# A change to a kernel

A Trainium2 kernel in raw Bass. Each change is traced through the code before it is run; then its result is given, and at the end why.

## The inputs

From the reference program:

~~~python
kernel_name = 'mk_xattn_ffn_d1_seqx_r4_061e3f'
~~~

The reference program's inputs, by name, type and shape:

~~~text
x: float32 [16, 100, 512]
ctx_2048: float32 [16, 361, 512]
itok_BxS_0_1023: int32 [16, 100]
L0_xattn_W_kvc: float32 [512, 128]
L0_xattn_W_dq: float32 [512, 192]
L0_xattn_W_uq: float32 [192, 2048]
L0_xattn_W_qr: float32 [192, 1024]
L0_xattn_W_uk: float32 [128, 2048]
L0_xattn_W_kr: float32 [128, 64]
L0_xattn_W_uv: float32 [128, 2048]
L0_xattn_W_o: float32 [2048, 512]
L0_ffn_gate_w: float32 [1408, 512]
L0_ffn_up_w: float32 [1408, 512]
L0_ffn_down_w: float32 [512, 1408]
L0_ffn_gate_s: float32 [1408]
L0_ffn_up_s: float32 [1408]
L0_ffn_down_s: float32 [512]
~~~

## The kernel

This version passes the check below. Parts that the changes do not touch are left out, as marked.

~~~python
from contextlib import ExitStack
import numpy as np
import concourse.bass as bass
from concourse import mybir
F32 = mybir.dt.float32
F32R = mybir.dt.float32r
I32 = mybir.dt.int32
U16 = mybir.dt.uint16
BF16 = mybir.dt.bfloat16
ALU = mybir.AluOpType
ACT = mybir.ActivationFunctionType
AX = mybir.AxisListType
P = 128
NB, LQ, LK, D = 16, 100, 361, 512
H, HD, R = 16, 128, 64
# ... lines 16 to 22 left out
KC = D // P
TOK = NB * LQ
GQ = 7
GK = GQ * WIN
HALF = P // 2
GR = P
GROUPS = 3
GSTART = (0, 13, 26)
STEP = 40
STEPS = 8
TB = STEP * STEPS
BLOCKS = TOK // TB
BG = STEPS * GROUPS
ALLG = BLOCKS * BG
PERIOD = 5
HH = H // 2
SR = GQ * HH
# ... lines 40 to 45 stand in the diff
SLOTS = STEPS
FAR = -2.0 ** 127
SPOTS = 2 * (GQ + 1)
MEANS = WIN
FIRST_ROW = LOOKBACK
FIRST_SEQS = (TB + LQ - 1) // LQ
WTOK = 2 * GQ * GROUPS
WSTEPS = 3
WROWS = WSTEPS * WTOK
# ... lines 55 to 61 stand in the diff
class Count:
    def __init__(self, per):
        self.per = per
    def __call__(self, b, k):
        return b * self.per + k
def build(nc, a):
    with ExitStack() as whole:
        def sb(name, shape, dt=F32, stack=whole):
            return stack.enter_context(nc.sbuf_tensor(name, shape, dt))
        def sem(name):
            return whole.enter_context(nc.semaphore(name))
        table = nc.dram_tensor("kv_table", [FIRST_ROW + NB * TROWS, ROW], F32, kind="Internal").ap()
# ... lines 74 to 88 stand in the diff
        low_flag = sb("low_flag", [1, 1], I32)
        qc = Compressed(sem, four, ps)
# ... lines 91 to 103 stand in the diff
            ("wl_hi", [P, H, P], F32R), ("wl_lo", [P, H, P], F32R), ("wl_2", [P, H, P], F32R),
            ("wr_hi", [P, H, R], F32R), ("wr_lo", [P, H, R], F32R), ("wr_2", [P, H, R], F32R),
            ("wdq", [P, KC, 2 * P], F32),
            ("mask", [P, GK], F32), ("other", [P, P], BF16), ("blocks", [P, GROUPS * GK], BF16),
            ("edge", [P, TOK // STEP, SPOTS], BF16),
            ("cosq", [GR, PERIOD * GROUPS, R // 2], F32),
            ("sinq", [GR, PERIOD * GROUPS, R], F32), ("idx_all", [WROWS, BLOCKS * WSETS], I32),
        ):
            w[name] = sb(name, shape, dt)
        fetch = Fetch(sb, sem)
        with ExitStack() as ctx:
# ... lines 115 to 123 stand in the diff
        self.landed = [sem(f"key_rows_in{i}") for i in range(WSETS)]
        self.written = [sem(f"tab_out{i}") for i in range(2)]
    def start(self, pool, table, k, idx):
# ... lines 127 to 131 left out
class Compressed:
    def __init__(self, sem, four, ps):
        self.ps, self.hi, self.lo = ps, (four[:, 0, :], four[:, 2, :]), (four[:, 1, :], four[:, 3, :])
        self.mm, self.hi_ok, self.lo_ok = (sem(f"qc_{s}") for s in ("mm", "hi_ok", "lo_ok"))
        self.c2 = Count(2)
    def make(self, pe, b, m, w, rowsT, ln):
        pe.wait_ge(ln.hi_ok, Count(NLT)(b, NLT))
# ... lines 139 to 142 left out
    def high(self, act, b):
        for m in range(2):
            act.wait_ge(self.mm, self.c2(b, m + 1))
            act.activation(self.hi[m], self.ps[:, m, 0:TB], ACT.Copy).then_inc(self.hi_ok, 1)
    def low(self, dve, b):
        for m in range(2):
            dve.wait_ge(self.hi_ok, self.c2(b, m + 1))
            dve.tensor_tensor(self.lo[m], self.ps[:, m, 0:TB], self.hi[m].bitcast(F32),
                              ALU.subtract).then_inc(self.lo_ok, 1)
class Setup:
    def __init__(self, mm, v_mm, l_lo, v_lo, r_lo, tab_sum, tab_done, front_in, const_in, edge_ok):
        self.mm, self.v_mm, self.l_lo, self.v_lo, self.r_lo = mm, v_mm, l_lo, v_lo, r_lo
        self.tab_sum, self.tab_done = tab_sum, tab_done
        self.front_in, self.const_in, self.edge_ok = front_in, const_in, edge_ok
def build_setup(nc, block, sem, a, w, ps, ident, table, rows, rowsT, four, ln, qc, fetch):
    with ExitStack() as ctx:
        def sb(name, shape, dt=F32, stack=ctx):
            return stack.enter_context(nc.sbuf_tensor(name, shape, dt))
        RAWS, HEADS = 4, 3
        UQ, UK, UV, QR, WO = 0, 2 * P, 3 * P, 4 * P, 5 * P
        HW = WO + D
        with ExitStack() as plain:
            raw = [sb(f"ctx_raw{i}", [P, KC, TROWS], F32, plain) for i in range(RAWS)]
        lo = [sb(f"ctx_lo{i}", [P, KC, TROWS], F32R) for i in range(RAWS)]
        hi = [sb("ctx_hi0", [P, KC, TROWS], F32R)]
# ... lines 168 to 170 left out
        part = [sb(f"tab_part{i}", [P, KT, ROW]) for i in range(2)]
# ... lines 172 to 198 left out
        pad, sums, mean, ctx_hi, ctx_lo = (sem(s) for s in ("pad", "sums", "mean", "ctx_hi", "ctx_lo"))
# ... lines 200 to 204 left out
        chain, x_in, front_in = sem("index_chain"), sem("first_rows_in"), sem("front_rows")
# ... lines 206 to 210 left out
        def _(sp):
            def load_ctx(n):
# ... lines 213 to 215 left out
                sp.dma_start(raw[i][:, :, 0:LK], a["ctxT"][n]).then_inc(ctx_in[i], 16)
# ... lines 217 to 230 left out
            for dst, name in ((segw[:, :], "segw"), (base[:, :], "row_base"), (segm, "segm"), (edge_of[:, :], "edge_of")):
                sp.dma_start(dst, a[name]).then_inc(seg_in, 16)
            sp.dma_start(other32[:, :], a["other"]).then_inc(mask_in, 16)
# ... lines 234 to 240 stand in the diff
                load_head(n)
        @block.gpsimd
        def _(pool):
# ... lines 244 to 251 left out
            def constants_in():
                pool.dma_start(ident[:, :], a["ident"]).then_inc(const_in, 16)
# ... lines 254 to 257 left out
            def rope(n):
                t = tab[n % 2]
                pool.wait_ge(tab_sum, n + 1)
                for hf in range(2):
                    pool.tensor_tensor(rc[:, :, 32 * hf:32 * hf + 32], t[:, :, KVC + 32 * hf:KVC + 32 * hf + 32],
                                       cosk[:, :, :], ALU.mult).then_inc(rope_c, 1)
                    pool.tensor_tensor(rs[:, :, 32 * hf:32 * hf + 32],
                                       t[:, :, KVC + 32 - 32 * hf:KVC + 64 - 32 * hf],
                                       sink[:, :, 32 * hf:32 * hf + 32], ALU.mult).then_inc(rope_s, 1)
                pool.wait_ge(rope_c, 2 * n + 2)
                pool.wait_ge(rope_s, 2 * n + 2)
                pool.tensor_tensor(t[:, :, KVC:ROW], rc[:, :, :], rs[:, :, :], ALU.add).then_inc(tab_done, 1)
                pool.wait_ge(tab_done, n + 1)
                pool.dma_start(table_rows[n], t[:, :, :]).then_inc(tab_out[n % 2], 16)
            def first_rows(k):
                pool.tensor_tensor(done_mark[0:WROWS, k:k + 1], ident[0:WROWS, 0:1], ident[0:WROWS, 0:1],
                                   ALU.add).then_inc(early_ok, 1)
# ... lines 275 to 397 left out
                dve.tensor_tensor(w["wvo_lo"][:, n, :], ps[:, 7, :], w["wvo_hi"][:, n, :].bitcast(F32),
                                  ALU.subtract).then_inc(v_lo, 1)
# ... lines 400 to 419 left out
        def _(pe):
# ... lines 421 to 465 left out
            ln.turn(pe, 0, 2, (0, 1))
            ln.turn(pe, 0, 3, (0, 1))
            weights(NB - 1)
            for m in range(2):
# ... lines 470 to 482 stand in the diff
        self.read = self.hi_ok if t_lo is None else self.lo_ok
        self.c4, self.c1 = Count(NLT), Count(1)
    def stats(self, dve, b, t):
        dve.bn_stats(self.st[:, t, :], self.rows[:, t, :]).then_inc(self.stats_ok, 1)
    def variance(self, dve, b):
        dve.wait_ge(self.stats_ok, self.c4(b, NLT))
        dve.memset(self.power[:, :], -0.5).then_inc(self.power_ok, 1)
        for t in range(NLT):
            dve.bn_aggr(self.mv[:, t, :], self.st[:, t, :]).then_inc(self.aggr_ok, 1)
        dve.wait_ge(self.aggr_ok, self.c4(b, NLT))
        dve.tensor_scalar(self.var[:, :], self.mv[:, :, 1], EPS, None, ALU.add).then_inc(self.var_ok, 1)
    def root(self, pool, b):
        pool.wait_ge(self.power_ok, self.c1(b, 1))
        pool.wait_ge(self.var_ok, self.c1(b, 1))
        pool.tensor_tensor(self.rstd[:, :], self.var[:, :], self.power[:, :], ALU.pow).then_inc(self.rstd_ok, 1)
    def normalise(self, dve, b, t):
        dve.wait_ge(self.rstd_ok, self.c1(b, 1))
        dve.tensor_scalar(self.rows[:, t, :], self.rows[:, t, :], self.mv[:, t, 0:1],
                          self.rstd[:, t:t + 1], ALU.subtract, ALU.mult).then_inc(self.norm_ok, 1)
    def turn(self, pe, b, t, banks):
        pe.wait_ge(self.norm_ok, self.c4(b, t + 1))
# ... lines 504 to 520 stand in the diff
        if n == 0:
            dve.wait_ge(x_in, 16 * loads)
        if n < NLT:
            self.stats(dve, b, n)
        elif n == NLT:
            self.variance(dve, b)
# ... lines 527 to 548 stand in the diff
            sp.wait_ge(self.stored[i], b * 32 + 16 * (t // 2))
        sp.dma_start(self.rows[i][:, :], self._tile(self.src, b, t)).then_inc(self.loaded[i], 16)
    def store(self, sp, b, t):
        sp.wait_ge(self.summed, Count(NLT)(b, t + 1))
        sp.dma_start(self._tile(self.dst, b, t), self.rows[t % 2][:, :]).then_inc(self.stored[t % 2], 16)
    def start(self, sp, b, fresh=False):
        self.load(sp, b, 0, fresh)
        self.load(sp, b, 1, fresh)
    def rest(self, sp, b):
        for t in range(0, NLT, 2):
            self.store(sp, b, t)
            self.store(sp, b, t + 1)
            if t + 2 < NLT:
                self.load(sp, b, t + 2)
                self.load(sp, b, t + 3)
    def add(self, dve, b, t, done, bank):
        i = t % 2
        dve.wait_ge(self.loaded[i], b * 32 + 16 * (t // 2) + 16)
        dve.wait_ge(done, Count(NLT)(b, t + 1))
        dve.tensor_tensor(self.rows[i][:, :], bank, self.rows[i][:, :], ALU.add).then_inc(self.summed, 1)
# ... lines 569 to 575 stand in the diff
    def sem(name):
        return ctx.enter_context(nc.semaphore(name))
    E = 2 * GROUPS
    sides = (slice(0, HALF), slice(HALF, P))
# ... lines 580 to 597 left out
    with ExitStack() as s2:
        oT = sb("oT", [P, KC, TB], stack=s2)
    ctx.enter_context(nc.sbuf_tensor("shared_space", [P, 2 * E * GK + 2 * GROUPS * SK + 32], F32))
# ... lines 601 to 605 left out
    mx = sb("score_max", [P, E])
    sd = [sb(f"score_shift{i}", [P, E, WIN]) for i in range(2)]
    ex = [sb(f"score_exp{i}", [P, E, WIN]) for i in range(2)]
# ... lines 609 to 618 stand in the diff
    gath = [sem(f"gathered{i}") for i in range(SLOTS)]
    tr_mm, tr_ev = sem("tr_mm"), sem("tr_ev")
    t_mm, t_ev, s_mm, s_red, mask_ok, s_max, s_sub, s_exp, s_sum, s_inv, s_pn, pf_ok = (
        sem(s) for s in ("t_mm", "t_ev", "s_mm", "s_red", "mask_ok", "s_max", "s_sub", "s_exp",
                         "s_sum", "s_inv", "s_pn", "pf_ok"))
    p_mm, p_ev, av_mm, lat_ev = (sem(s) for s in ("p_mm", "p_ev", "av_mm", "lat_ev"))
    oh_ok, ol_ok, oh_mm, o_mm, oT_act, oT_dve, bt_mm = (
        sem(s) for s in ("oh_ok", "ol_ok", "oh_mm", "o_mm", "oT_act", "oT_dve", "bt_mm"))
    c1, c2, c4, c8, c16, c12, c24 = (Count(n) for n in (1, 2, NLT, STEPS, 16, 12, 24))
# ... lines 628 to 631 left out
    q_out = [("lat", h) for h in range(H)] + [("rope", h) for h in range(HH)]
# ... lines 633 to 647 left out
    def turn_back(pe, b):
# ... lines 649 to 655 left out
    def add_back(dve, b, t):
# ... lines 657 to 659 left out
    def join_bits(eng, c, done):
        eng.wait_ge(ffn_in[c], 16)
        k = len(ACT_PARTS) + DVE_PARTS.index(c)
        eng.tensor_reduce(low_mass[:, k:k + 1], low_halves(c), AX.X, ALU.max).then_inc(done, 1)
    def sum_halves(act, c):
        k = ACT_PARTS.index(c)
        act.wait_ge(ffn_in[c], 16)
        if k:
            act.wait_ge(bits_act, k)
        act.activation(halves[:, :], low_halves(c), ACT.Copy, accum_out=low_mass[:, k:k + 1]).then_inc(bits_act, 1)
    @block.sync
    def _(sp):
        def body(b, first, last):
            if first:
                sp.wait_ge(setup.mm, NB - 3)
                spread(0, 0, True)
                spread(0, 1, True)
                sp.wait_ge(setup.mm, NB - 2)
                spread(0, 2, True)
                sp.wait_ge(setup.mm, NB - 1)
                sp.wait_ge(setup.front_in, 16)
                for out in fetch.written:
                    sp.wait_ge(out, 16)
                for side in range(2):
                    lone = side * HALF + GK
                    sp.dma_start(kvg[lone:lone + 1, :, :, :].rearrange("p s g r -> p (s g r)"),
# ... lines 686 to 697 stand in the diff
            res.start(sp, b, fresh=first)
            if first:
                for s in range(WSTEPS, STEPS):
                    spread(0, s, True)
            if not last:
                for s in range(STEPS):
                    spread(b + 1, s, False)
# ... lines 705 to 719 left out
    def _(pool):
        def gather(b, k):
            if k == 2:
                for s in range(WSTEPS):
# ... lines 724 to 729 stand in the diff
        def mask_block(b, first):
            if not first:
                pool.wait_ge(s_mm, c16(b - 1, 16))
            pool.tensor_tensor(
# ... lines 734 to 736 left out
                .to_broadcast([P, STEPS, SPOTS, HH]), ALU.add).then_inc(mask_ok, 1)
        def rotate(b, s, first):
# ... lines 739 to 753 left out
            pool.wait_ge(rot_cs, c24(b, 3 * s + 3))
            pool.tensor_tensor(rot[s % 2][:, :, :, :], rc[:, :, :].unsqueeze(2).to_broadcast([GR, GROUPS, 2, R]),
                              rs[:, :, :].unsqueeze(2).to_broadcast([GR, GROUPS, 2, R]), ALU.add).then_inc(rot_ok, 1)
        def body(b, first, last):
            if first:
                pool.wait_ge(setup.const_in, 80)
                pool.wait_ge(setup.edge_ok, 1)
                pool.wait_ge(setup.r_lo, 2 * NB)
                load_index(0)
                mask_block(0, True)
                pool.wait_ge(lone_in, 32)
                for i in range(2):
                    pool.wait_ge(fetch.written[i], 16 * (NB // 2))
                rotate(0, 0, True)
                rotate(0, 1, True)
                gather(0, 2)
                for s in range(2, STEPS):
                    rotate(0, s, True)
            else:
                for s in range(2):
                    rotate(b, s, False)
# ... lines 775 to 780 stand in the diff
                gather(b + 1, 0)
                gather(b + 1, 1)
                ln.root(pool, b + 1)
                gather(b + 1, 2)
# ... lines 785 to 792 stand in the diff
            kind, h = q_out[o]
            if 4 <= o < 20:
# ... lines 795 to 801 left out
            for n in some:
                wt, xs = parts[n]
                last = pe.matmul(ps[:, q_bank(o), 0:TB], w[wt][:, hs, :].rearrange("p h c -> p (h c)"), xs[:, :],
                                 start=(n == 0), stop=(n == 4))
            if n == 4:
                last.then_inc(q_mm, 1)
# ... lines 808 to 826 left out
        def mask_and_rope(b, s):
            if s == 0:
                pe.wait_ge(mask_ok, c1(b, 1))
# ... lines 830 to 841 left out
        def latent(b, s):
            pe.wait_ge(t_ev, c8(b, s + 1))
            for e in range(2):
                for g in range(GROUPS):
                    for side in range(2):
                        last = pe.matmul(out(e, g, side),
                                         q_lat[:, e, queries(s, g, side), :].rearrange("p q i -> p (q i)"),
                                         ktn[s % 2][:, keys(g, side)], start=False, stop=(g == GROUPS - 1),
                                         skip_group_check=True)
                last.then_inc(s_mm, 1)
        def turn_probs(b, s):
# ... lines 853 to 856 left out
            for g in range(GROUPS):
                for e in range(2):
                    for side in range(2):
                        lo = side * HALF
# ... lines 861 to 874 left out
        def body(b, first, last_block):
# ... lines 876 to 936 left out
            for h in range(H):
                pe.wait_ge(oh_ok, c16(b, h + 1))
                for m in range(KC):
                    cols = slice(m * P, (m + 1) * P)
# ... lines 941 to 951 left out
    def _(act):
# ... lines 953 to 963 left out
        def take_probs(b, s):
            act.wait_ge(p_mm, c8(b, s + 1))
            for side in range(2):
                act.activation(pt[s % 2][side * HALF:side * HALF + GK, :], ps[0:GK, 4 + side, 0:GROUPS * SK],
                               ACT.Copy).then_inc(p_ev, 1)
        def take_values(b, s):
            act.wait_ge(av_mm, c8(b, s + 1))
            for side in range(2):
                if side:
                    act.wait_ge(lat_ev, c16(b, 2 * s + 1))
                act.activation(
                    side_tokens(s, side), ps[:, 6 + side, 0:GROUPS * SK].rearrange("p (g e r) -> p g e r", g=GROUPS, e=2),
                    ACT.Copy).then_inc(lat_ev, 1)
        def high_latent(b, h):
            if h >= RING:
                act.wait_ge(oh_mm, c16(b, h - RING + 1))
                act.wait_ge(ol_ok, c16(b, h - RING + 1))
            act.activation(o_hi[h % RING], q_lat[:, h % 2, :, h // 2], ACT.Copy).then_inc(oh_ok, 1)
        def body(b, first, last):
            if first:
                act.wait_ge(setup.tab_done, NB)
                act.wait_ge(setup.front_in, 16)
                act.wait_ge(setup.r_lo, 2 * NB - 2)
            for o in range(0, len(q_out), 2):
# ... lines 988 to 990 left out
                act.wait_ge(q_mm, c24(b, o + 1))
                act.activation(q_dst(o), ps[:, q_bank(o), 0:TB], ACT.Copy).then_inc(q_act, 1)
# ... lines 993 to 1020 left out
            if not last:
                qc.high(act, b + 1)
            if last:
# ... lines 1024 to 1031 stand in the diff
        unrolled(act, body)
    @block.vector
    def _(dve):
        def window(b, s):
            for e in range(2):
                dve.wait_ge(s_mm, c16(b, 2 * s + e + 1))
                dve.tensor_reduce(sc[:, e * GROUPS:(e + 1) * GROUPS, :],
                                  ps[:, e, 0:GROUPS * GK].rearrange("p (g q j) -> p g j q", g=GROUPS, q=GQ),
                                  AX.X, ALU.max).then_inc(s_red, 1)
            dve.wait_ge(s_red, c16(b, 2 * s + 2))
            dve.tensor_reduce(mx[:, :], sc[:, :, :], AX.X, ALU.max).then_inc(s_max, 1)
# ... lines 1043 to 1046 left out
        def probs(b, s):
            dve.wait_ge(s_exp, c8(b, s + 1))
            dve.tensor_reduce(tot[:, :], ex[s % 2][:, :, :], AX.X, ALU.add).then_inc(s_sum, 1)
# ... lines 1050 to 1063 left out
        def low_latent(b, h):
            dve.wait_ge(oh_ok, c16(b, h + 1))
            if h >= RING:
# ... lines 1067 to 1072 stand in the diff
                ln_f.piece(dve, 0, piece, ffn_x_in)
            else:
                ln.piece(dve, b + 1, piece, x_in, loads=b + 1)
        def body(b, first, last):
            if first:
                dve.wait_ge(setup.const_in, 80)
                dve.wait_ge(setup.tab_done, NB)
                dve.wait_ge(setup.front_in, 16)
            for o in range(1, len(q_out), 2):
                dve.wait_ge(q_mm, c24(b, o + 1))
                dve.tensor_copy(q_dst(o), ps[:, q_bank(o), 0:TB]).then_inc(q_dve, 1)
                if o in adds and not first:
                    add_back(dve, b - 1, adds.index(o))
                if o in stats:
                    next_norm(b, last, stats.index(o))
            for s in range(AHEAD - 1):
                window(b, s)
                probs(b, s)
            for s in range(STEPS):
                if s + AHEAD - 1 < STEPS:
                    window(b, s + AHEAD - 1)
                    probs(b, s + AHEAD - 1)
                if NLT <= s + 1 < NLT + 3:
                    next_norm(b, last, s + 1)
                if last:
                    for t in tiles_at(s):
                        ln_f.low(dve, 0, t, (2, 3))
            for h in range(RING):
                low_latent(b, h)
            if not last:
                qc.low(dve, b + 1)
            for h in range(RING, H):
                low_latent(b, h)
# ... lines 1106 to 1128 stand in the diff
    @block.sync
    def _(sp):
# ... lines 1131 to 1138 stand in the diff
            else:
                res.rest(sp, b - 1)
# ... lines 1141 to 1163 stand in the diff
        weights = ffn["raw"][:, c, cols]
        return weights if part == "hi" else weights.bitcast(F32)
    @block.tensor
    def _(pe):
        def turn_back(b, t):
            if t == 0:
                pe.wait_ge(d_act, c2(b, 2))
                pe.wait_ge(d_dve, c2(b, 2))
# ... lines 1172 to 1179 stand in the diff
            pe.matmul(ps[0:1, 3, 0:1], low_any[:, :], low_any[:, :], start=True, stop=True).then_inc(any_mm, 1)
        def take_flag():
            pe.wait_ge(flag_ok, 1)
            return pe.value_load(low_flag[0:1, 0:1], min_val=0, max_val=P)
        def body(b, first, last_block, some_low):
            pe.wait_ge(ln.lo_ok, c4(b, NLT))
            for c in range(IC):
# ... lines 1187 to 1193 stand in the diff
                        for k in range(KC):
                            product(which, "raw", xT_hi[:, k, :].bitcast(F32), k, start=False, stop=False)
                def high():
                    for which in range(2):
                        for k in range(KC):
                            product(which, "hi", xT_hi[:, k, :], k, start=False, stop=False)
                for which in range(2):
                    if c >= 2:
                        pe.wait_ge(hf_ok if which else silu_ok, cI(b, c - 1))
                    for k in range(KC - 1):
                        product(which, "hi", xT_lo[:, k, :], k, start=(k == 0), stop=False)
# ... lines 1205 to 1210 stand in the diff
                with pe.Else():
# ... lines 1212 to 1219 stand in the diff
            for m in range(KC):
# ... lines 1221 to 1227 stand in the diff
                def high():
                    for c in range(IC):
                        product("hi", h_hi[:, c, :], c, start=False, stop=False)
                for c in range(IC - 1):
# ... lines 1232 to 1234 left out
                if m == 0:
                    pe.wait_ge(hh_ok, cI(b, IC))
# ... lines 1237 to 1240 left out
                if m == 0:
                    pe.wait_ge(hl_ok, cI(b, IC))
                product("hi", h_lo[:, IC - 1, :], IC - 1, start=False, stop=True).then_inc(d_mm, 1)
                if m < 2 and not last_block:
                    ln.turn(pe, b + 1, 2 * m, (6, 7))
                    ln.turn(pe, b + 1, 2 * m + 1, (6, 7))
            if last_block:
                for t in range(NLT):
# ... lines 1249 to 1257 stand in the diff
            act.wait_ge(hf_ok, cI(b, c + 1))
            act.activation(h_hi[:, c, :], hf[:, c % 2, :], ACT.Copy).then_inc(hh_ok, 1)
        def body(b, first, last):
            for c in range(IC):
# ... lines 1262 to 1268 stand in the diff
            high(b, IC - 1)
# ... lines 1270 to 1290 stand in the diff
        def low(b, c):
            dve.wait_ge(hh_ok, cI(b, c + 1))
# ... lines 1293 to 1306 stand in the diff
                    low(b, c - 1)
                if first and c < 2:
                    attn_add_back(dve, BLOCKS - 1, 2 * c)
                    attn_add_back(dve, BLOCKS - 1, 2 * c + 1)
                if not first and c in (0, 3):
                    for t in ((0, 1) if c == 0 else (2, 3)):
                        add_back(b - 1, t)
                if c >= IC - 7 and not last:
                    ln.piece(dve, b + 1, c - IC + 7, x_in, loads=b + 2)
            low(b, IC - 1)
# ... lines 1317 to 1323 stand in the diff
                    ln.low(dve, b + 1, 2 * m + 1, (6, 7))
            if last:
                add_back(b, 0)
                add_back(b, 1)
# ... lines 1328 to 1342 stand in the diff
    half = R // 2
    inv_freq = (1.0 / (f(10000.0) ** (np.arange(half, dtype=f) / f(half)))).astype(f)
    ang = np.arange(LK, dtype=f)[:, None] * inv_freq
    cos, sin = np.cos(ang).astype(f), np.sin(ang).astype(f)
    kpos = np.minimum(np.arange(TROWS), LK - 1).reshape(KT, P).T
    first = np.array([s * STEP + g for s in range(TOK // STEP) for g in GSTART])
# ... lines 1349 to 1417 left out
~~~

## The check

Each version is built for the chip and then run in the instruction-level simulator with its race detector on. The run must end, and the outputs must be finite and agree with the reference within bounds. A version can fail by a data race, a semaphore race, a deadlock, NaN or inf, wrong values, a read of memory that it has not written, or a refusal by the build. The simulator fills memory that was never written with NaN and refuses most reads of bytes that still belong to an earlier tile.

## Change 1, to the kernel above

~~~diff
--- before.py
+++ after.py
@@ -40,6 +40,9 @@
 SK = 2 * SR
 LT = 80
 NLT = TB // LT
+FT = 400
+FLT = FT // NLT
+FB = TOK // FT
 ROW = KVC + R
 KT = 3
 TROWS = KT * P
@@ -55,7 +58,8 @@
 WSETS = (STEPS + WSTEPS - 1) // WSTEPS
 IC = INTER // P
 WR = 2 * KC * P + D
-ACT_PARTS = (3, 5, 7, 9)
+SOON = 4
+ACT_PARTS = (0, 2, 4, 6, 8, 10)
 DVE_PARTS = tuple(c for c in range(IC) if c not in ACT_PARTS)
 RING = 4
 AHEAD = 3
@@ -74,15 +78,14 @@
         x1 = nc.dram_tensor("x1_rows", [TOK, D], F32, kind="Internal").ap()
         ps = whole.enter_context(nc.psum_tensor("ps", [P, 8, 512], F32))
         ident = sb("ident", [P, P])
-        rows = sb("rows", [LT, NLT, D])
+        rows = sb("rows", [FLT, NLT, D])
         with ExitStack() as plain:
             rowsT32 = sb("rowsT32", [P, KC, TB], F32, plain)
             four32 = sb("four32", [P, KC, TB], F32, plain)
-        rowsT = sb("rowsT", [P, KC, TB], F32R)
+        sb("rowsT_place", [P, KC, TB], F32)
         four = sb("four", [P, KC, TB], F32R)
-        ln_q = NormStage("lnq", sb, sem, rows, rowsT32, None, ps, ident)
-        ln_f = NormStage("lnf", sb, sem, rows, rowsT, four, ps, ident)
-        sums = [sb(f"residual{i}", [LT, D]) for i in range(2)]
+        ln_q = NormStage("lnq", sb, sem, rows, LT, rowsT32, None, ps, ident)
+        sums = [sb(f"residual{i}", [FLT, D]) for i in range(2)]
         scale = sb("ffn_scale", [P, 2 * IC + KC])
         low_mass = sb("low_mass", [P, IC])
         low_any = sb("low_any", [P, 1])
@@ -91,13 +94,15 @@
         ffn = {}
         with ExitStack() as places:
             width = 0
-            for name, shape, dt in (("h_hi", [P, IC, TB], F32R), ("h_lo", [P, IC, TB], F32R),
-                                    ("silu", [P, 2, TB], F32), ("hidden", [P, 2, TB], F32),
-                                    ("yT", [P, KC, TB], F32)):
+            for name, shape, dt in (("h_hi", [P, IC, FT], F32R), ("h_lo", [P, IC, FT], F32R),
+                                    ("silu", [P, 2, FT], F32), ("hidden", [P, 2, FT], F32),
+                                    ("yT", [P, KC, FT], F32)):
                 ffn[name] = sb(name, shape, dt, places)
                 width += shape[1] * shape[2]
             sb("ffn_gap", [P, 2 * H * D - width], F32, places)
+            xT_hi, xT_lo = (sb(f"ffn_x_{part}", [P, KC, FT], F32R, places) for part in ("hi", "lo"))
             ffn["raw"] = sb("ffn_raw", [P, IC, WR], F32R, places)
+        ln_f = NormStage("lnf", sb, sem, rows, FLT, xT_hi, xT_lo, ps, ident)
         w = {}
         for name, shape, dt in (
             ("wvo_hi", [P, H, D], F32R), ("wvo_lo", [P, H, D], F32R),
@@ -115,9 +120,9 @@
             with nc.Block() as block:
                 setup = build_setup(nc, block, sem, a, w, ps, ident, table, rows, rowsT32, four32, ln_q, qc, fetch)
                 shared = build_attention(nc, block, ctx, a, w, ffn, ps, ident, table, x1, rows, rowsT32, four, low_mass,
-                                         ln_q, ln_f, sums, qc, fetch, setup)
-                build_ffn(nc, block, ctx, a, ffn, ps, ident, x1, rows, rowsT, four, ln_f, sums, scale, shared,
-                          low_mass, low_any, low_flag)
+                                         low_any, ln_q, ln_f, sums, qc, fetch, setup)
+                build_ffn(nc, block, ctx, a, ffn, ps, ident, x1, rows, xT_hi, xT_lo, ln_f, sums, scale, shared,
+                          low_any, low_flag)
 class Fetch:
     def __init__(self, sb, sem):
         self.rows = [sb(f"key_rows{i}", [WROWS, WIN * ROW]) for i in range(2)]
@@ -234,7 +239,7 @@
             sp.dma_start(blocks32[:, :], a["blocks"]).then_inc(mask_in, 16)
             load_ctx(3)
             load_head(2)
-            sp.dma_start(rows[:, :, :], a["x"][0:TB, :].rearrange("(t p) d -> p t d", p=LT)).then_inc(x_in, 16)
+            sp.dma_start(rows[0:LT, :, :], a["x"][0:TB, :].rearrange("(t p) d -> p t d", p=LT)).then_inc(x_in, 16)
             for n in range(HEADS, NB):
                 if n + 1 < NB:
                     load_ctx(n + 1)
@@ -470,13 +475,14 @@
                 qc.make(pe, 0, m, w, rowsT, ln)
     return Setup(mm, v_mm, l_lo, v_lo, r_lo, tab_sum, tab_done, front_in, const_in, edge_ok)
 class NormStage:
-    def __init__(self, tag, sb, sem, rows, t_hi, t_lo, ps, ident):
-        self.rows, self.t_hi, self.t_lo, self.ps, self.ident = rows, t_hi, t_lo, ps, ident
-        self.st = sb(f"{tag}_st", [LT, NLT, 6])
-        self.mv = sb(f"{tag}_mv", [LT, NLT, 2])
-        self.var = sb(f"{tag}_var", [LT, NLT])
-        self.rstd = sb(f"{tag}_rstd", [LT, NLT])
-        self.power = sb(f"{tag}_power", [LT, NLT])
+    def __init__(self, tag, sb, sem, rows, size, t_hi, t_lo, ps, ident):
+        self.size = size
+        self.rows, self.t_hi, self.t_lo, self.ps, self.ident = rows[0:size, :, :], t_hi, t_lo, ps, ident
+        self.st = sb(f"{tag}_st", [size, NLT, 6])
+        self.mv = sb(f"{tag}_mv", [size, NLT, 2])
+        self.var = sb(f"{tag}_var", [size, NLT])
+        self.rstd = sb(f"{tag}_rstd", [size, NLT])
+        self.power = sb(f"{tag}_power", [size, NLT])
         self.stats_ok, self.power_ok, self.aggr_ok, self.var_ok, self.rstd_ok, self.norm_ok, self.turned, \
             self.hi_ok, self.lo_ok = (
                 sem(f"{tag}_{s}") for s in ("stats", "power", "aggr", "var", "rstd", "norm", "turned", "hi", "lo"))
@@ -504,17 +510,17 @@
         if t >= 2:
             pe.wait_ge(self.read, self.c4(b, t - 1))
         for c in range(KC):
-            last = pe.transpose(self.ps[:, banks[t % 2], c * LT:(c + 1) * LT],
-                                self.rows[:, t, c * P:(c + 1) * P], self.ident[0:LT, 0:LT])
+            last = pe.transpose(self.ps[:, banks[t % 2], c * self.size:(c + 1) * self.size],
+                                self.rows[:, t, c * P:(c + 1) * P], self.ident[0:self.size, 0:self.size])
         last.then_inc(self.turned, 1)
     def _bank(self, t, banks):
-        return self.ps[:, banks[t % 2], 0:KC * LT].rearrange("p (c t) -> p c t", c=KC)
+        return self.ps[:, banks[t % 2], 0:KC * self.size].rearrange("p (c t) -> p c t", c=KC)
     def high(self, act, b, t, banks):
         act.wait_ge(self.turned, self.c4(b, t + 1))
-        act.activation(self.t_hi[:, :, t * LT:(t + 1) * LT], self._bank(t, banks), ACT.Copy).then_inc(self.hi_ok, 1)
+        act.activation(self.t_hi[:, :, t * self.size:(t + 1) * self.size], self._bank(t, banks), ACT.Copy).then_inc(self.hi_ok, 1)
     def low(self, dve, b, t, banks):
         dve.wait_ge(self.hi_ok, self.c4(b, t + 1))
-        cols = slice(t * LT, (t + 1) * LT)
+        cols = slice(t * self.size, (t + 1) * self.size)
         dve.tensor_tensor(self.t_lo[:, :, cols], self._bank(t, banks), self.t_hi[:, :, cols].bitcast(F32),
                           ALU.subtract).then_inc(self.lo_ok, 1)
     def piece(self, dve, b, n, x_in, loads=1):
@@ -527,22 +533,22 @@
         else:
             for t in range(2):
                 self.normalise(dve, b, 2 * (n - NLT - 1) + t)
-def blocks_of(eng, body):
+def ffn_blocks(eng, body):
     body(0, True, False)
-    with eng.Fori(1, BLOCKS - 1) as b:
+    with eng.Fori(1, FB - 1) as b:
         body(b, False, False)
-    body(BLOCKS - 1, False, True)
+    body(FB - 1, False, True)
 def unrolled(eng, body):
     for b in range(BLOCKS):
         body(b, b == 0, b == BLOCKS - 1)
 class Residual:
-    def __init__(self, tag, sem, rows, src, dst):
-        self.src, self.dst, self.rows = src, dst, rows
+    def __init__(self, tag, sem, rows, size, src, dst):
+        self.src, self.dst, self.size, self.rows = src, dst, size, [r[0:size, :] for r in rows]
         self.loaded = [sem(f"{tag}_in{i}") for i in range(2)]
         self.summed = sem(f"{tag}_sum")
         self.stored = [sem(f"{tag}_out{i}") for i in range(2)]
     def _tile(self, ap, b, t):
-        return ap[bass.ds(b * TB + t * LT, LT), :]
+        return ap[bass.ds((b * NLT + t) * self.size, self.size), :]
     def load(self, sp, b, t, fresh=False):
         i = t % 2
         if not fresh:
@@ -569,7 +575,7 @@
     def finish(self, sp):
         for s in self.stored:
             sp.wait_ge(s, 32 * BLOCKS)
-def build_attention(nc, block, ctx, a, w, ffn, ps, ident, table, x1, rows, rowsT, four, low_mass, ln, ln_f,
+def build_attention(nc, block, ctx, a, w, ffn, ps, ident, table, x1, rows, rowsT, four, low_mass, low_any, ln, ln_f,
                     sums, qc, fetch, setup):
     def sb(name, shape, dt=F32, stack=ctx):
         return stack.enter_context(nc.sbuf_tensor(name, shape, dt))
@@ -609,10 +615,10 @@
     tot = sb("exp_sum", [P, E])
     inv = sb("exp_inv", [P, E])
     pn = sb("prob", [P, E, WIN])
-    res = Residual("res", sem, sums, a["x"], x1)
+    res = Residual("res", sem, sums, LT, a["x"], x1)
     x_in, ffn_x_in, tick = sem("x_in"), sem("x1_in"), sem("waited_tick")
     ffn_in = [sem(f"ffn_in{c}") for c in range(IC)]
-    bits_act, bits_dve = sem("low_bits_act"), sem("low_bits_dve")
+    bits_act, bits_dve, any_step = sem("low_bits_act"), sem("low_bits_dve"), sem("any_step")
     q_mm, q_act, q_dve = (sem(s) for s in ("q_mm", "q_act", "q_dve"))
     idx_ok, rot_cs, rot_ok = (sem(s) for s in ("idx_ok", "rot_cos_sin", "rot_ok"))
     lone_in = sem("lone_rows_in")
@@ -686,12 +692,12 @@
                                  table[0:SLOTS * GROUPS, :].rearrange("(o q) r -> o (q r)", o=1)).then_inc(lone_in, 16)
             sp.wait_ge(ln.turned, c4(b, NLT))
             if not last:
-                sp.dma_start(rows[:, :, :], a["x"][bass.ds((b + 1) * TB, TB), :]
+                sp.dma_start(rows[0:LT, :, :], a["x"][bass.ds((b + 1) * TB, TB), :]
                              .rearrange("(t p) d -> p t d", p=LT)).then_inc(x_in, 16)
             else:
                 for s in res.stored:
-                    sp.wait_ge(s, 32)
-                sp.dma_start(rows[:, :, :], x1[0:TB, :].rearrange("(t p) d -> p t d", p=LT)
+                    sp.wait_ge(s, 64)
+                sp.dma_start(rows[:, :, :], x1[0:FT, :].rearrange("(t p) d -> p t d", p=FLT)
                              ).then_inc(ffn_x_in, 16)
             if not first:
                 res.rest(sp, b - 1)
@@ -724,6 +730,8 @@
                     pool.wait_ge(gath[s], gathered(b))
             pool.tensor_tensor(waited[:, k:k + 1], ident[0:WROWS, 0:1], ident[0:WROWS, 0:1], ALU.add).then_inc(tick, 1)
             fetch.start(pool, table, k, idx)
+        def load_weights(c):
+            pool.dma_start(ffn["raw"][:, c, :], a["ffn_w"][c].bitcast(F32R)).then_inc(ffn_in[c], 16)
         def load_index(b):
             pool.tensor_copy(idx[:, :], w["idx_all"][:, bass.ds(b * WSETS, WSETS)]).then_inc(idx_ok, 1)
             pool.wait_ge(idx_ok, c1(b, 1))
@@ -775,6 +783,10 @@
                 mask_block(b, False)
                 for s in range(2, STEPS):
                     rotate(b, s, False)
+            if last:
+                pool.wait_ge(q_mm, c24(b, len(q_out)))
+                for c in range(SOON):
+                    load_weights(c)
             if not last:
                 pool.wait_ge(tick, Count(WSETS)(b, 1))
                 load_index(b + 1)
@@ -785,8 +797,8 @@
         unrolled(pool, body)
         ln_f.root(pool, 0)
         pool.wait_ge(av_mm, BLOCKS * STEPS)
-        for c in range(IC):
-            pool.dma_start(ffn["raw"][:, c, :], a["ffn_w"][c].bitcast(F32R)).then_inc(ffn_in[c], 16)
+        for c in range(SOON, IC):
+            load_weights(c)
     @block.tensor
     def _(pe):
         def query(b, o, some=range(5)):
@@ -1024,8 +1036,8 @@
                 act.activation(silu_ready[:, :], ident[:, 0:1], ACT.Silu)
             for h in range(RING, H):
                 high_latent(b, h)
-                if last and h % 3 == 0:
-                    sum_halves(act, ACT_PARTS[(h - 6) // 3])
+                if last and h % 2 == 0:
+                    sum_halves(act, ACT_PARTS[(h - RING) // 2])
             act.wait_ge(o_mm, c16(b, H))
             for m in (0, 2):
                 act.activation(oT[:, m, :], ps[:, 4 + m, 0:TB], ACT.Copy).then_inc(oT_act, 1)
@@ -1067,6 +1079,12 @@
                 dve.wait_ge(o_mm, c16(b, h - RING + 1))
             dve.tensor_tensor(o_lo[h % RING], q_lat[:, h % 2, :, h // 2], o_hi[h % RING].bitcast(F32),
                               ALU.subtract).then_inc(ol_ok, 1)
+        def low_parts():
+            dve.wait_ge(bits_act, len(ACT_PARTS))
+            dve.wait_ge(bits_dve, len(DVE_PARTS))
+            dve.tensor_scalar(low_mass[:, :], low_mass[:, :], 0.0, None, ALU.not_equal).then_inc(any_step, 1)
+            dve.wait_ge(any_step, 1)
+            dve.tensor_reduce(low_any[:, :], low_mass[:, :], AX.X, ALU.max).then_inc(any_step, 1)
         adds, stats = (5, 7, 13, 17), (3, 9, 15, 21)
         def next_norm(b, last, piece):
             if last:
@@ -1106,23 +1124,21 @@
                 if last and h % 2 == 1 and (h - RING) // 2 < len(DVE_PARTS):
                     join_bits(dve, DVE_PARTS[(h - RING) // 2], bits_dve)
             if last:
-                for c in DVE_PARTS[(H - RING) // 2:]:
-                    join_bits(dve, c, bits_dve)
+                low_parts()
             dve.wait_ge(o_mm, c16(b, H))
             for m in (1, 3):
                 dve.tensor_copy(oT[:, m, :], ps[:, 4 + m, 0:TB]).then_inc(oT_dve, 1)
         unrolled(dve, body)
-    return (res, turn_back, add_back, ffn_x_in, ffn_in, bits_act, bits_dve)
-def build_ffn(nc, block, ctx, a, ffn, ps, ident, x1, rows, rowsT, four, ln, sums, scale, attention,
-              low_mass, low_any, low_flag):
+    return (res, turn_back, add_back, ffn_x_in, ffn_in, any_step)
+def build_ffn(nc, block, ctx, a, ffn, ps, ident, x1, rows, xT_hi, xT_lo, ln, sums, scale, attention,
+              low_any, low_flag):
     def sem(name):
         return ctx.enter_context(nc.semaphore(name))
     h_hi, h_lo, act_g, hf, oT = (ffn[s] for s in ("h_hi", "h_lo", "silu", "hidden", "yT"))
-    xT_hi, xT_lo = rowsT, four
-    attn_res, attn_turn_back, attn_add_back, x_in, ffn_in, bits_act, bits_dve = attention
+    attn_res, attn_turn_back, attn_add_back, x_in, ffn_in, any_step = attention
     s_in, tail_in, tail_out = sem("scale_in"), sem("tail_in"), sem("tail_out")
-    any_step, any_mm, flag_ok = (sem(s) for s in ("any_step", "any_mm", "flag_ok"))
-    res = Residual("fres", sem, sums, x1, a["out"])
+    any_mm, flag_ok = sem("any_mm"), sem("flag_ok")
+    res = Residual("fres", sem, sums, FLT, x1, a["out"])
     g_mm, u_mm, silu_ok, hf_ok, hh_ok, hl_ok, d_mm, d_act, d_dve, y_mm = (
         sem(s) for s in ("g_mm", "u_mm", "silu_ok", "hf_ok", "hh_ok", "hl_ok", "d_mm", "d_act", "d_dve", "y_mm"))
     cI, c4, c2 = Count(IC), Count(NLT), Count(2)
@@ -1131,8 +1147,8 @@
         def body(b, first, last):
             if not last:
                 sp.wait_ge(ln.turned, c4(b, NLT))
-                sp.dma_start(rows[:, :, :], x1[bass.ds((b + 1) * TB, TB), :]
-                             .rearrange("(t p) d -> p t d", p=LT)).then_inc(x_in, 16)
+                sp.dma_start(rows[:, :, :], x1[bass.ds((b + 1) * FT, FT), :]
+                             .rearrange("(t p) d -> p t d", p=FLT)).then_inc(x_in, 16)
             if first:
                 attn_res.rest(sp, BLOCKS - 1)
                 attn_res.finish(sp)
@@ -1141,23 +1157,23 @@
             res.start(sp, b, fresh=first)
         sp.dma_start(scale[:, :], a["ffn_scale"]).then_inc(s_in, 16)
         for s in attn_res.stored:
-            sp.wait_ge(s, 64)
-        blocks_of(sp, body)
-        tail = x1[bass.ds((BLOCKS - 1) * TB, TB), :], a["out"][bass.ds((BLOCKS - 1) * TB, TB), :]
-        sp.wait_ge(ln.turned, NLT * BLOCKS)
+            sp.wait_ge(s, 96)
+        ffn_blocks(sp, body)
+        tail = x1[bass.ds((FB - 1) * FT, FT), :], a["out"][bass.ds((FB - 1) * FT, FT), :]
+        sp.wait_ge(ln.turned, NLT * FB)
         for t in range(2, NLT):
-            sp.dma_start(rows[:, t, :], tail[0][t * LT:(t + 1) * LT, :]).then_inc(tail_in, 16)
+            sp.dma_start(rows[:, t, :], tail[0][t * FLT:(t + 1) * FLT, :]).then_inc(tail_in, 16)
         for t in range(2):
-            res.store(sp, BLOCKS - 1, t)
+            res.store(sp, FB - 1, t)
         for t in range(2, NLT):
-            sp.wait_ge(res.summed, NLT * (BLOCKS - 1) + t + 1)
-            sp.dma_start(tail[1][t * LT:(t + 1) * LT, :], rows[:, t, :]).then_inc(tail_out, 16)
+            sp.wait_ge(res.summed, NLT * (FB - 1) + t + 1)
+            sp.dma_start(tail[1][t * FLT:(t + 1) * FLT, :], rows[:, t, :]).then_inc(tail_out, 16)
         for s in res.stored:
-            sp.wait_ge(s, 32 * (BLOCKS - 1) + 16)
+            sp.wait_ge(s, 32 * (FB - 1) + 16)
         sp.wait_ge(tail_out, 16 * (NLT - 2))
     @block.gpsimd
     def _(pool):
-        with pool.Fori(1, BLOCKS) as b:
+        with pool.Fori(1, FB) as b:
             ln.root(pool, b)
     def wt(part, c, which, k):
         cols = slice(which * KC * P + k * P, which * KC * P + (k + 1) * P)
@@ -1172,8 +1188,8 @@
             if t >= 2:
                 pe.wait_ge(res.summed, c4(b, t - 1))
             for k in range(KC):
-                last = pe.transpose(ps[0:LT, 6 + t % 2, k * P:(k + 1) * P],
-                                    oT[:, k, t * LT:(t + 1) * LT], ident[:, :])
+                last = pe.transpose(ps[0:FLT, 6 + t % 2, k * P:(k + 1) * P],
+                                    oT[:, k, t * FLT:(t + 1) * FLT], ident[:, :])
             last.then_inc(y_mm, 1)
         def flag_product():
             pe.wait_ge(any_step, 2)
@@ -1187,7 +1203,7 @@
                 if first:
                     pe.wait_ge(ffn_in[c], 16)
                 def product(which, part, xs, k, **flags):
-                    return pe.matmul(ps[:, 2 * which + c % 2, 0:TB], wt(part, c, which, k), xs, skip_group_check=True,
+                    return pe.matmul(ps[:, 2 * which + c % 2, 0:FT], wt(part, c, which, k), xs, skip_group_check=True,
                                      **flags)
                 def exact():
                     for which in range(2):
@@ -1205,6 +1221,7 @@
                     if first and c == 0 and which == 0:
                         flag_product()
                 if first and c == 0:
+                    attn_turn_back(pe, BLOCKS - 1)
                     some_low = take_flag()
                 with pe.If(some_low != 0):
                     exact()
@@ -1212,8 +1229,6 @@
                     high()
                 for which, done in ((0, g_mm), (1, u_mm)):
                     product(which, "hi", xT_lo[:, KC - 1, :], KC - 1, start=False, stop=True).then_inc(done, 1)
-                if first and c == 0:
-                    attn_turn_back(pe, BLOCKS - 1)
                 if not first and c in (0, 3):
                     for t in ((0, 1) if c == 0 else (2, 3)):
                         turn_back(b - 1, t)
@@ -1221,7 +1236,7 @@
                 if m >= 2:
                     pe.wait_ge(d_dve if m % 2 else d_act, c2(b, m // 2))
                 def product(part, xs, c, **flags):
-                    return pe.matmul(ps[:, 4 + m % 2, 0:TB], wt(part, c, 2, m), xs, skip_group_check=True, **flags)
+                    return pe.matmul(ps[:, 4 + m % 2, 0:FT], wt(part, c, 2, m), xs, skip_group_check=True, **flags)
                 def exact():
                     for c in range(IC):
                         product("raw", h_hi[:, c, :].bitcast(F32), c, start=False, stop=False)
@@ -1249,9 +1264,9 @@
                     turn_back(b, t)
             return some_low
         some_low = body(0, True, False, None)
-        with pe.Fori(1, BLOCKS - 1) as b:
+        with pe.Fori(1, FB - 1) as b:
             body(b, False, False, some_low)
-        body(BLOCKS - 1, False, True, some_low)
+        body(FB - 1, False, True, some_low)
     @block.scalar
     def _(act):
         def high(b, c):
@@ -1262,7 +1277,7 @@
                 act.wait_ge(g_mm, cI(b, c + 1))
                 if c >= 2:
                     act.wait_ge(hf_ok, cI(b, c - 1))
-                act.activation(act_g[:, c % 2, :], ps[:, c % 2, 0:TB], ACT.Silu,
+                act.activation(act_g[:, c % 2, :], ps[:, c % 2, 0:FT], ACT.Silu,
                                scale=scale[:, c:c + 1]).then_inc(silu_ok, 1)
                 if c:
                     high(b, c - 1)
@@ -1270,21 +1285,15 @@
             for m in range(KC):
                 if m % 2 == 0:
                     act.wait_ge(d_mm, c4(b, m + 1))
-                    act.activation(oT[:, m, :], ps[:, 4 + m % 2, 0:TB], ACT.Copy,
+                    act.activation(oT[:, m, :], ps[:, 4 + m % 2, 0:FT], ACT.Copy,
                                    scale=scale[:, 2 * IC + m:2 * IC + m + 1]).then_inc(d_act, 1)
                 if m < 2 and not last:
                     ln.high(act, b + 1, 2 * m, (6, 7))
                     ln.high(act, b + 1, 2 * m + 1, (6, 7))
         act.wait_ge(s_in, 16)
-        blocks_of(act, body)
+        ffn_blocks(act, body)
     @block.vector
     def _(dve):
-        def low_parts():
-            dve.wait_ge(bits_act, len(ACT_PARTS))
-            dve.wait_ge(bits_dve, len(DVE_PARTS))
-            dve.tensor_scalar(low_mass[:, :], low_mass[:, :], 0.0, None, ALU.not_equal).then_inc(any_step, 1)
-            dve.wait_ge(any_step, 1)
-            dve.tensor_reduce(low_any[:, :], low_mass[:, :], AX.X, ALU.max).then_inc(any_step, 1)
         def low_flag_out():
             dve.wait_ge(any_mm, 1)
             dve.tensor_copy(low_flag[:, :], ps[0:1, 3, 0:1]).then_inc(flag_ok, 1)
@@ -1293,14 +1302,14 @@
             dve.tensor_tensor(h_lo[:, c, :], hf[:, c % 2, :], h_hi[:, c, :].bitcast(F32),
                               ALU.subtract).then_inc(hl_ok, 1)
         def add_back(b, t):
-            res.add(dve, b, t, y_mm, ps[0:LT, 6 + t % 2, :])
+            res.add(dve, b, t, y_mm, ps[0:FLT, 6 + t % 2, :])
         def body(b, first, last):
             for c in range(IC):
                 dve.wait_ge(u_mm, cI(b, c + 1))
                 dve.wait_ge(silu_ok, cI(b, c + 1))
                 if c >= 2:
                     dve.wait_ge(hl_ok, cI(b, c - 1))
-                dve.scalar_tensor_tensor(out=hf[:, c % 2, :], in0=ps[:, 2 + c % 2, 0:TB],
+                dve.scalar_tensor_tensor(out=hf[:, c % 2, :], in0=ps[:, 2 + c % 2, 0:FT],
                                          scalar=scale[:, IC + c:IC + c + 1], in1=act_g[:, c % 2, :],
                                          op0=ALU.mult, op1=ALU.mult).then_inc(hf_ok, 1)
                 if c:
@@ -1317,7 +1326,7 @@
             for m in range(KC):
                 if m % 2:
                     dve.wait_ge(d_mm, c4(b, m + 1))
-                    dve.tensor_scalar(oT[:, m, :], ps[:, 4 + m % 2, 0:TB],
+                    dve.tensor_scalar(oT[:, m, :], ps[:, 4 + m % 2, 0:FT],
                                       scale[:, 2 * IC + m:2 * IC + m + 1], None, ALU.mult).then_inc(d_dve, 1)
                 if m < 2 and not last:
                     ln.low(dve, b + 1, 2 * m, (6, 7))
@@ -1328,15 +1337,14 @@
                 dve.wait_ge(tail_in, 16 * (NLT - 2))
                 for t in range(2, NLT):
                     dve.wait_ge(y_mm, c4(b, t + 1))
-                    dve.tensor_tensor(rows[:, t, :], ps[0:LT, 6 + t % 2, :], rows[:, t, :],
+                    dve.tensor_tensor(rows[:, t, :], ps[0:FLT, 6 + t % 2, :], rows[:, t, :],
                                       ALU.add).then_inc(res.summed, 1)
         dve.wait_ge(s_in, 16)
-        low_parts()
         low_flag_out()
         body(0, True, False)
-        with dve.Fori(1, BLOCKS - 1) as b:
+        with dve.Fori(1, FB - 1) as b:
             body(b, False, False)
-        body(BLOCKS - 1, False, True)
+        body(FB - 1, False, True)
 def constants():
     import numpy as np
     f = np.float32
~~~

### Trace

1. Hunks in order.
- Constants: FT=400, FLT=100, FB=4; SOON=4; six ACT_PARTS.
- Build: `rows` and the residuals grow to 100 partitions. `rowsT` becomes a placeholder. `ln_f` moves below `places`.
- Places: FFN buffers take FT columns. `xT_hi`, `xT_lo` enter between `ffn_gap` and `ffn_raw`.
- Setup load uses `rows[0:LT]`.
- NormStage and Residual take a size; `ffn_blocks` replaces `blocks_of`.
- Attention SP: stored wait 32 to 64, load of x1[0:400].
- Pool: four weight parts load after `q_mm`, the rest after `av_mm`.
- ACT: more low-half sums in the head loop; DVE: `low_parts` moves into attention.
- FFN: x1 wait 96, tail sizes, `attn_turn_back` moved before `take_flag`, FB loops.

2. Shapes. 1600 tokens give 5 blocks of 320 and 4 blocks of 400. FFN loops run b=0, then 1 and 2, then 3. A norm bank holds KC*100 = 400 fp32 and a product holds 400, both within the 512 that the Trainium skill's PSUM page allows. The transposes use `ident[0:100, 0:100]` for 100 partitions. Pool runs `root` for 0 in attention, then 1 to 3. These agree.

3. x1 readiness. x1[0:400] needs old tiles 0 to 4. Each block adds 32 to each `stored` semaphore, so 64 on both covers blocks 0 and 1, rows 0 to 639. At body 4, SP has already issued `rest` for blocks 0 to 2, so 64 is reachable. In the FFN, `sp.wait_ge(s, 96)` covers rows 0 to 959. Body 0 then loads rows 400 to 799, and `finish` precedes the load of rows 800 to 1199. Closed by the 96 wait.

4. Could the earlier weight loads hit live weights? Let X be the byte offset where `places` opens. The gap makes its first part 2*H*D = 16384 words, 65536 bytes. `xT_hi` and `xT_lo` take 6400 bytes each, so raw starts at X+78336. Four parts of 1536 words end at X+102912. `wl_*` and `wr_*` need 24576+12288 bytes after `wvo_*`, followed by 4096 bytes of `wdq`. The loads therefore touch query weights and a little of `wdq`. `pool.wait_ge(q_mm, c24(b, len(q_out)))` in the last block comes after the last query product, and no `qc` remains to be made. Closed by that wait. Later parts are issued after `av_mm`.

5. Low-half sums. Even h from 4 to 14 gives indices 0 to 5, which matches six ACT_PARTS. DVE has six odd slots, and `bits_dve` must reach `len(DVE_PARTS)`. The removed tail loop would matter only for more than six. INTER is left out; nothing printed contradicts it. ACT and DVE wait on `ffn_in`, whose Pool loads depend on `q_mm` for the first four parts and `av_mm` for the rest, both of which PE reaches before the output heads. No cycle is visible.

6. Could moving `attn_turn_back` hang? PE now turns back before the first `u_mm`, while DVE adds back tiles 0 and 1 only after `u_mm`. If `turn_back` waited on a sum between tiles, there would be a cycle. Its body, lines 649 to 655, is left out. The oT evacuation uses banks 4 to 7, enough for four tiles without reuse. This remains a possible risk and not a finding. DVE's `low_flag_out` needs only `any_mm`, issued before it.

7. Where does the relocated `ln_f` live? `places` is an ExitStack, and its buffers are released on leaving it. The kernel depends on `w` then taking those same bytes: the gap pads the first part to exactly `wvo_hi` plus `wvo_lo`. Now `ln_f = NormStage("lnf", sb, ...)` runs after the release and before `w`, allocating `st` (96 bytes), `mv` (32), `var`, `rstd` and `power` (16 each) from `whole`. These are the first allocations at X. `h_hi` was also the first allocation at X.

8. So `ln_f.st` and `mv` overlap `h_hi[:, 0, 0:32]` on partitions 0 to 99, with the other three just behind. Is `h_hi` live when they are written? FFN block 0: ACT writes `h_hi[:, 0, :]`, signalled by `hh_ok`. DVE's `low(b, 0)` waits for it. At `c >= IC - 7`, DVE runs `ln.piece(b+1)`, and `stats` writes `st[:, t, :]`, 24 bytes per tile. Variance then writes `mv`, `power` and `var`, and Pool writes `rstd`. After the c loop, PE's down projection reads `h_hi[:, 0, :]` in `high()` for each m. At least the first 32 token columns of chunk 0 are now statistics. Nothing rewrites them before the read.

9. Is that a race? DVE waited on `hh_ok` for c=0 before overwriting. PE waits `hh_ok` at IC before `high()`; ACT's last increment follows DVE's last `hf_ok`, which follows the variance piece. DVE waits for `rstd_ok` in the piece at IC-2, so Pool's write is ordered too. On the printed lines the accesses are ordered, and the damage is to values.

10. A second effect comes earlier. `w` is pushed up by at least 176 bytes, so `wvo_lo` ends at least 176 bytes past X+65536, where `xT_hi` begins. In attention block 4, `ln_f.high` for tile 0 writes `xT_hi[:, 0, 0:100]`, 400 bytes from that address. These land on the last 44 or more columns of `wvo_lo[:, 15, :]`. DVE's `ln_f.low` waits for that high write inside the step loop, before any `low_latent`. ACT's write is therefore done when head 15's product reads `wvo_lo`. A small correction term is replaced by normalised activations of order one. x1 rows of block 4 become finite and wrong. Head 15's turn waits `oh_ok`, later in ACT's order, so this too looks ordered.

11. Correction to step 4: the shift moves `wdq` to at least X+102576, still touching only bytes dead after the queries. That closure holds.

12. Weighing. Both overlaps follow from allocating `ln_f` after the release, and both hit on every schedule with finite data. The attention damage comes first, then the down projection of FFN blocks 0 to 2. A race report on an unseen wait, or a hang in the left-out `turn_back`, is less likely. The forecast is wrong values.

Verdict before the run: it gives wrong values (chance of passing: 14 in 100).

### Result

The version read memory that it had not written, or went out of bounds.

~~~text
RuntimeError: Attempt to read data for sbuf tensor wvo_lo (id: 38) accessed memory that's potentially conflicting with
  - ffn_x_hi (line 74, 
~~~

## Trying a fix

Step 10 found this fault. The message, cut after "(line 74,", names a read of `wvo_lo` whose bytes conflict with `ffn_x_hi`: the shift caused by allocating `ln_f` between `places` and `w`. Allocating it before `places` also cures the `h_hi` overlap of step 8.

~~~diff
--- before.py
+++ after.py
@@ -86,4 +86,5 @@
         four = sb("four", [P, KC, TB], F32R)
         ln_q = NormStage("lnq", sb, sem, rows, LT, rowsT32, None, ps, ident)
+        ln_f = NormStage("lnf", sb, sem, rows, FLT, four, four, ps, ident)
         sums = [sb(f"residual{i}", [FLT, D]) for i in range(2)]
         scale = sb("ffn_scale", [P, 2 * IC + KC])
@@ -103,5 +104,5 @@
             xT_hi, xT_lo = (sb(f"ffn_x_{part}", [P, KC, FT], F32R, places) for part in ("hi", "lo"))
             ffn["raw"] = sb("ffn_raw", [P, IC, WR], F32R, places)
-        ln_f = NormStage("lnf", sb, sem, rows, FLT, xT_hi, xT_lo, ps, ident)
+        ln_f.t_hi, ln_f.t_lo = xT_hi, xT_lo
         w = {}
         for name, shape, dt in (
~~~

`w` again opens where `places` opened, so `wvo_lo` ends where `ffn_x_hi` starts, and the statistics lie below both. The placeholder `four` keeps `read` on `lo_ok`; both targets are rebound before any use. The space total is unchanged. The main risks are `ffn_raw`, which now reaches 12800 bytes further over left-out attention buffers, and the earlier `attn_turn_back`. A pass is more likely than either. Chance of passing: 76 in 100.

The patched version passed the check.

The run confirms that the patched version passes the check; it was not run on a chip. It cures the fault: nothing permanent is allocated between `places` and `w`, and no order is added or overlap given up. Passing `four` only keeps `read` on `lo_ok`. The forecast's "left-out attention buffers" under `ffn_raw` rested on unprinted lines. The pass shows no fault there or in the earlier `attn_turn_back`, and tests neither hunk alone.

## Why change 1 failed

The rule that decides the case comes from the check: most reads of bytes that still belong to an earlier tile are refused, this read of `wvo_lo` among them. Before the change both norm stages were allocated ahead of `places`, so `w` opened at the address where `places` had opened, and `ffn_gap` padded the first part to exactly the two `wvo` tensors. A chip would be harmed: by the code's arithmetic the activations replace weight bytes. This was not run.

The trace in hindsight. Steps 7 and 10 found the cause. Step 12 went wrong with "The forecast is wrong values": it assumed that the simulator would carry the overwritten bytes to the output comparison. The check's stated refusal was never applied to the pair that step 10 had just named, although that read comes before any output is compared.

Step 4 tested only the raw weights against the query weights. It skipped `xT_hi` and `xT_lo`, which moved onto `wl_hi` and part of `wl_lo` by design; step 10 met only the `wvo_lo` edge.

The recounted X+78336 and X+102912 hold, and 176 bytes and 44 columns hold as lower bounds. The overlap of steps 7 and 8 is absent from the patched version, whose stage is allocated before `places`. The turn-back order questioned in step 6 remains there, and that version passed.

To carry over. When a permanent buffer is allocated between a released overlay and the tensors meant to reuse its bytes, recompute both layouts. For a new overlap that is written and then read under another name, expect this checker, which refuses most such reads, to refuse the read before any value is compared.
